# Conditioned normalised residual block followed by routed expert feed-forward with layer norm

A Trainium2 kernel in raw Bass, and a series of changes to it. Each change is traced through the code, then its result is given.

The kernel first turns a time value into per-channel scale and shift through small matrix layers, then runs two normalise, affine, SiLU and project blocks per sample, and then an expert feed-forward layer with GELU and a row normalisation. Every float32 operand of the large products is split into a high part made on `act` and a low part made on `dve` or `pool`, and `pe` sums three products of these parts in PSUM. After a start-up that handles sample 0 and the first block of sample 1, a loop of `STEPS + LAG` ticks on each compute engine works through one hidden tile per tick, with the blocks of the next sample and the row norm of the previous one interleaved. Expert weights arrive in pairs of tiles in the three slots of `stage`, and `wi_*`, `wo_*` and `g_*` rotate over two or three slots. Counting semaphores, raised as chunks, tiles or transfers finish, order all engines and DMAs.

## The inputs

The reference program's inputs, by name, type and shape:

~~~text
x: float32 [16, 512, 512]
condB_t: float32 [16]
itok_B_0_7: int32 [16]
L0_cond_W1: float32 [128, 512]
L0_cond_b1: float32 [512]
L0_cond_W2: float32 [512, 512]
L0_cond_b2: float32 [512]
L0_cond_Wsc: float32 [512, 512]
L0_cond_bsc: float32 [512]
L0_cond_Wsh: float32 [512, 512]
L0_cond_bsh: float32 [512]
L0_cond_gamma: float32 [512, 512]
L0_cond_beta: float32 [512, 512]
L0_cond_W_in: float32 [512, 512]
L0_cond_b_in: float32 [512]
L0_cond_W_out: float32 [512, 512]
L0_cond_b_out: float32 [512]
L1_cond_Wi: float32 [8, 512, 2048]
L1_cond_bi: float32 [8, 2048]
L1_cond_Wo: float32 [8, 2048, 512]
L1_cond_bo: float32 [8, 512]
L1_cond_gamma: float32 [8, 512]
L1_cond_beta: float32 [8, 512]
~~~

## The kernel

This version passes the check below.

~~~python
from contextlib import ExitStack
import numpy as np
import concourse.bass as bass
from concourse import mybir
P = 128
F32 = mybir.dt.float32
F32R = mybir.dt.float32r
I32 = mybir.dt.int32
ACT = mybir.ActivationFunctionType
ALU = mybir.AluOpType
REDUCE_ADD = bass.bass_isa.ReduceOp.add
B, S, D = 16, 512, 512
EMB = 128
EXPERTS, HID = 8, 2048
DC = D // P
ST = S // P
HT = HID // P
STEPS = B * HT
PAIRS = STEPS // 2
FIRST_PAIR = 2
LAG = 2
EPS_A = 1e-5
EPS_B = 1e-12
B1, B2, BSC, BSH, BIN, BOUT = (i * DC for i in range(6))
TURN_1 = 6.28125
TURN_2 = round((2 * np.pi - TURN_1) * 2**20) / 2**20
TURN_3 = float(2 * np.pi - TURN_1 - TURN_2)
ROUND = float(3 << 22)
PI_BELOW = 3.1415925
X_STATS, X_CENTRE, X_AFFINE, X_SILU, X_SPLIT, W_IN_AT = -3, -2, -1, 0, 1, 2
A_CENTRE, A_AFFINE, A_SILU, A_SPLIT, W_OUT_AT = 7, 8, 9, 10, 11
R_BIAS, R_EVAC, R_STATS, R_CENTRE, R_OUT = 0, 2, 6, 9, 11
TURN_AT = {2: (0, 1), 3: (1, 6), 4: (6, 11), 5: (11, 16)}
BLOCK = 32
QUADS = [(h, s) for h in range(P // BLOCK) for s in range(P // BLOCK)]
TURN = [0, 2, 1] + list(range(3, 2 * B))
H_BEFORE = {n: n - 1 for n in range(4, 2 * B)} | {1: 0, 3: 1}
def turn_of(b, which):
    return TURN[2 * b + which]
def block_a_due(k, at, tiles=1, first=2):
    for m in range(tiles):
        b, rest = divmod(k - at - m, HT)
        if rest == 0 and first <= b + 1 < B:
            yield b + 1, m
def last_norm_due(k, at):
    b, rest = divmod(k - at, HT)
    if rest == 0 and 0 <= b - 1 < B - 1:
        yield b - 1
def const_columns():
    half = EMB // 2
    step = np.float32(-np.log(10000.0) / (half - 1))
    freq = np.exp((np.arange(half, dtype=np.float32) * step).astype(np.float64)).astype(np.float32)
    turns = np.repeat(np.float32([0.0, 0.25]), half)
    radians = np.repeat(np.float32([0.0, np.pi / 2]), half)
    return np.stack([np.concatenate([freq, freq]), turns, radians], axis=1).astype(np.float32)
def build(nc, xT, t, itok, consts, small, W1, W2, Wsc, Wsh, gammaT, betaT, W_in, W_out,
          expert_w, expert_bi, expert_rows, y):
    ctx = ExitStack()
    with ctx:
        def sb(name, shape, dt=F32):
            return ctx.enter_context(nc.sbuf_tensor(name, shape, dt))
        def ps(name):
            return ctx.enter_context(nc.psum_tensor(name, [P, 512], F32))
        def sem(name):
            return ctx.enter_context(nc.semaphore(name))
        gamma_sb = sb("gamma_sb", [P, DC, S])
        beta_sb = sb("beta_sb", [P, DC, S])
        w_hi = [sb(f"w{n}_hi", [P, DC, D], F32R) for n in range(2)]
        w_lo = [sb(f"w{n}_lo", [P, DC, D], F32R) for n in range(2)]
        x_sb = [sb(f"x{n}", [P, DC, S]) for n in range(2)]
        work = sb("work", [P, DC, S])
        h_hi = sb("h_hi", [P, DC, S], F32R)
        h_lo = sb("h_lo", [P, DC, S], F32R)
        x2_hi = [sb(f"x2_hi{n}", [P, DC, S], F32R) for n in range(2)]
        x2_lo = [sb(f"x2_lo{n}", [P, DC, S], F32R) for n in range(2)]
        NSTAGE = 3
        stage = sb("stage", [P, NSTAGE, 2, 2, 512])
        NWI, NWO = 2, 3
        wi_hi = sb("wi_hi", [P, NWI, DC, P], F32R)
        wi_lo = sb("wi_lo", [P, NWI, DC, P], F32R)
        wo_hi = sb("wo_hi", [P, NWO, D], F32R)
        wo_lo = sb("wo_lo", [P, NWO, D], F32R)
        g_sb = sb("g_sb", [P, 2, S])
        NG = 3
        g_hi = sb("g_hi", [P, NG, S], F32R)
        g_lo = sb("g_lo", [P, NG, S], F32R)
        x2_turned = sb("x2_turned", [P, ST, D])
        r_sb = sb("r_sb", [P, ST, D])
        rows = sb("rows", [P, 3, D])
        bi_sb = sb("bi_sb", [P, 2, HT])
        cc = sb("cc", [P, 3])
        table_use = sb("table_use", [P, 1])
        small_sb = sb("small_sb", [P, 6 * DC])
        idx = sb("idx", [1, B], I32)
        t_sb = sb("t_sb", [P, B])
        enc = sb("enc", [P, 4, B])
        enc_sin = sb("enc_sin", [P, B])
        m1 = sb("m1", [P, DC, BLOCK])
        m2 = sb("m2", [P, DC, BLOCK])
        mlp_turned = [sb(f"mlp_turned{n}", [P, DC, BLOCK]) for n in range(3)]
        scale_sb = sb("scale_sb", [P, DC, B])
        shift_sb = sb("shift_sb", [P, DC, B])
        bn = sb("bn", [P, DC, 6])
        mv = sb("mv", [P, 2, 2])
        st_sum = sb("st_sum", [P, 2])
        st_tmp = sb("st_tmp", [P, 3])
        neg_mean_all = sb("neg_mean", [P, 4])
        rstd_all = sb("rstd", [P, 4])
        minus_half = sb("minus_half", [P, ST])
        bn_r = sb("bn_r", [P, ST, 6])
        mv_r = sb("mv_r", [P, ST, 2])
        ve_r = sb("ve_r", [P, ST])
        rstd_r = sb("rstd_r", [P, ST])
        w1_raw = g_sb[:, 0, :]
        w2_raw, wsc_raw, wsh_raw = (
            stage[:, n].rearrange("p a b n -> p (a b) n") for n in range(3))
        w_raw = [r_sb, x2_turned]
        out_acc = [ps(f"out_acc{n}") for n in range(ST)]
        hid_ps = [ps(f"hid_ps{n}") for n in range(2)]
        blk_ps = [ps(f"blk_ps{n}") for n in range(2)]
        ld_small, ld_t, ld_w1, ld_w2, ld_wsc, ld_wsh = (
            sem(f"ld_{n}") for n in ("small", "t", "w1", "w2", "wsc", "wsh"))
        ld_affine = [sem(f"ld_affine{c}") for c in range(DC)]
        ld_w_in = [sem(f"ld_w_in{c}") for c in range(DC)]
        ld_w_out = sem("ld_w_out")
        ld_x = [sem("ld_x0"), sem("ld_x1")]
        ld_stage = [sem(f"ld_stage{n}") for n in range(NSTAGE)]
        ld_bi = [sem("ld_bi0"), sem("ld_bi1")]
        ld_rows = sem("ld_rows")
        st_y = sem("st_y")
        s_enc = sem("s_enc")
        s_sin = sem("s_sin")
        s_mm1, s_mm2, s_mmsc, s_mmsh = (sem(f"s_mm{n}") for n in ("1", "2", "sc", "sh"))
        s_m1, s_m2, s_cond = sem("s_m1"), sem("s_m2"), sem("s_cond")
        s_pad = sem("s_pad")
        s_mturn = sem("s_mturn")
        s_whi, s_wlo = sem("s_whi"), sem("s_wlo")
        s_half = sem("s_half")
        s_bn = sem("s_bn")
        s_mv = sem("s_mv")
        s_pool = sem("s_pool")
        s_stat = sem("s_stat")
        s_cen, s_aff = sem("s_cen"), sem("s_aff")
        s_silu, s_hhi = sem("s_silu"), sem("s_hhi")
        s_hlo = sem("s_hlo")
        s_blk = sem("s_blk")
        s_a = sem("s_a")
        s_x2 = sem("s_x2")
        s_x2hi, s_x2lo = sem("s_x2hi"), sem("s_x2lo")
        s_wihi, s_wilo, s_wohi, s_wolo = (sem(f"s_{n}") for n in ("wihi", "wilo", "wohi", "wolo"))
        s_up = sem("s_up")
        s_gelu = sem("s_gelu")
        s_ghi, s_glo = sem("s_ghi"), sem("s_glo")
        s_down = sem("s_down")
        s_acc = sem("s_acc")
        s_turn = sem("s_turn")
        s_rbias = sem("s_rbias")
        s_r, s_rbn, s_rmv, s_rcen, s_rout = (sem(f"s_r{n}") for n in ("", "bn", "mv", "cen", "out"))
        s_rve, s_rstd = sem("s_rve"), sem("s_rstd")
        ticks = range(STEPS + LAG)
        def work_of(b, which):
            return r_sb if (b, which) == (1, 0) else work
        def neg_mean(b, which):
            return neg_mean_all[:, 2 * (b % 2) + which:2 * (b % 2) + which + 1]
        def rstd(b, which):
            return rstd_all[:, 2 * (b % 2) + which:2 * (b % 2) + which + 1]
        def a_of(b):
            return r_sb if b == 1 else work
        def h_of(b, which):
            return (x2_hi[1], x2_lo[1]) if (b, which) == (1, 0) else (h_hi, h_lo)
        def block_bank(b, which, m):
            if b == 0:
                return out_acc[m]
            if (b, which) == (1, 0):
                return (blk_ps + hid_ps)[m]
            return blk_ps[m % 2]
        block = ctx.enter_context(nc.Block())
        @block.sync
        def _(sp):
            chunked = "(c p) n -> p c n"
            sp.dma_start(t_sb[:, :], t.partition_broadcast(P)).then_inc(ld_t, 16)
            sp.dma_start(cc[:, :], consts).then_inc(ld_t, 16)
            sp.dma_start(w1_raw, W1).then_inc(ld_w1, 16)
            sp.dma_start(small_sb[:, :], small).then_inc(ld_small, 16)
            sp.dma_start(idx[:, :], itok.rearrange("(a b) -> a b", a=1)).then_inc(ld_small, 16)
            def load_whole(dst, src, done):
                sp.dma_start(dst[:, :, :], src.rearrange(chunked, p=P)).then_inc(done, 16)
            load_whole(w2_raw, W2, ld_w2)
            load_whole(x_sb[0], xT[0], ld_x[0])
            load_whole(wsc_raw, Wsc, ld_wsc)
            load_whole(wsh_raw, Wsh, ld_wsh)
            for c in range(DC):
                for dst, src, done in ((gamma_sb, gammaT, ld_affine), (beta_sb, betaT, ld_affine),
                                       (w_raw[0], W_in, ld_w_in)):
                    sp.dma_start(dst[:, c, :], src[c * P:(c + 1) * P, :]).then_inc(done[c], 16)
            load_whole(x_sb[1], xT[1], ld_x[1])
            load_whole(w_raw[1], W_out, ld_w_out)
            sp.wait_ge(ld_small, 32)
            def load_x(b):
                sp.wait_ge(s_turn, len(QUADS) * (b - 1))
                sp.dma_start(x_sb[b % 2][:, :, :], xT[b].rearrange(chunked, p=P)) \
                  .then_inc(ld_x[b % 2], 16)
            def load_pair(p, expert):
                slot = p % NSTAGE
                if p < NSTAGE:
                    sp.wait_ge((s_mm2, s_mmsc, s_mmsh)[p], 1)
                else:
                    sp.wait_ge(s_wolo, 2 * (p - NSTAGE) + 2)
                src = expert_w[bass.ds(expert, 1), p % (HT // 2)].rearrange("e p n -> p (e n)")
                sp.dma_start(stage[:, slot].rearrange("p a b n -> p (a b n)"), src) \
                  .then_inc(ld_stage[slot], 16)
            def load_bi(b, expert):
                if b >= 2:
                    sp.wait_ge(s_ghi, HT * (b - 1))
                sp.dma_start(bi_sb[:, b % 2, :], expert_bi[bass.ds(expert, 1)]
                             .rearrange("e p n -> p (e n)")).then_inc(ld_bi[b % 2], 16)
            def load_rows(b, expert):
                if b >= 1:
                    sp.wait_ge(s_rout, ST * b)
                sp.dma_start(rows[:, :, :].rearrange("p a n -> p (a n)"),
                             expert_rows[bass.ds(expert, 1), :].to_broadcast([P, 3 * D])) \
                  .then_inc(ld_rows, 16)
            def store_y(b):
                sp.wait_ge(s_rout, ST * (b + 1))
                sp.dma_start(y[b].rearrange("(s p) n -> p s n", p=P), r_sb[:, :, :]) \
                  .then_inc(st_y, 16)
            expert = sp.value_load(idx[0:1, 0:1], min_val=0, max_val=EXPERTS - 1)
            per = HT // 2
            load_bi(0, expert)
            for b in range(B):
                for j in range(per):
                    load_pair(per * b + j, expert)
                    if j == 0 and b >= 1:
                        if b >= 2:
                            store_y(b - 2)
                        load_rows(b - 1, row_expert)
                    if j == 4 and b + 2 < B:
                        load_x(b + 2)
                row_expert = expert
                if b + 1 < B:
                    expert = sp.value_load(idx[0:1, b + 1:b + 2], min_val=0, max_val=EXPERTS - 1)
                    load_bi(b + 1, expert)
            store_y(B - 2)
            load_rows(B - 1, row_expert)
            for s in range(ST):
                sp.wait_ge(s_rout, ST * (B - 1) + s + 1)
                sp.dma_start(y[B - 1, s * P:(s + 1) * P, :], r_sb[:, s, :]).then_inc(st_y, 16)
            sp.wait_ge(st_y, 16 * (B - 1 + ST))
        @block.tensor
        def _(pe):
            def layer(bank, src, w):
                for c in range(DC):
                    last = pe.matmul(bank[0:BLOCK, :], src[:, c, :], w[:, c, :],
                                     start=(c == 0), stop=(c == DC - 1))
                return last
            pe.wait_ge(ld_w1, 16)
            pe.wait_ge(s_sin, 1)
            for m in range(DC):
                last = pe.matmul(blk_ps[0][:, m * B:(m + 1) * B], w1_raw[:, m * P:(m + 1) * P],
                                 enc_sin[:, :], start=True, stop=True)
            last.then_inc(s_mm1, 1)
            pe.wait_ge(ld_w2, 16)
            pe.wait_ge(s_pad, 1)
            pe.wait_ge(s_m1, DC)
            layer(blk_ps[1], m1, w2_raw).then_inc(s_mm2, 1)
            pe.wait_ge(s_m2, 1)
            pe.wait_ge(ld_wsc, 16)
            layer(hid_ps[0], m2, wsc_raw).then_inc(s_mmsc, 1)
            pe.wait_ge(ld_wsh, 16)
            layer(hid_ps[1], m2, wsh_raw).then_inc(s_mmsh, 1)
            def three(dst, w, xs, start=False, stop=False):
                for i, (wp, xp) in enumerate(((0, 0), (0, 1), (1, 0))):
                    last = pe.matmul(dst, w[wp], xs[xp], start=start and i == 0, stop=stop and i == 2)
                return last
            def block_products(b, which, m, c):
                cols = slice(m * P, (m + 1) * P)
                hi, lo = h_of(b, which)
                return three(block_bank(b, which, m)[:, :],
                             (w_hi[which][:, c, cols], w_lo[which][:, c, cols]),
                             (hi[:, c, :], lo[:, c, :]), start=(c == 0), stop=(c == DC - 1))
            def first_block(b, which):
                if b == 1:
                    pe.wait_ge(s_cond, 2)
                order = [(m, c) for c in range(DC // 2) for m in range(DC)] + \
                        [(m, c) for m in range(DC) for c in range(DC // 2, DC)]
                for m, c in order:
                    if m == 0:
                        pe.wait_ge(s_wlo, DC * which + c + 1)
                        pe.wait_ge(s_hlo, DC * turn_of(b, which) + c + 1)
                    last = block_products(b, which, m, c)
                    if c == DC - 1:
                        last.then_inc(s_blk, 1)
            def block_tile(b, which, m):
                if m >= 2:
                    pe.wait_ge(s_x2 if which else s_a, DC * b + m - 1)
                elif which:
                    pe.wait_ge(s_a, DC * b + m + 3)
                else:
                    pe.wait_ge(s_x2, DC * (b - 1) + m + 3)
                for c in range(DC):
                    if m == 0:
                        pe.wait_ge(s_hlo, DC * turn_of(b, which) + c + 1)
                    last = block_products(b, which, m, c)
                last.then_inc(s_blk, 1)
            def up(k):
                b, i = divmod(k, HT)
                pe.wait_ge(s_wilo, k + 1)
                if k < 2:
                    pe.wait_ge(s_a, 2 * DC)
                else:
                    pe.wait_ge(s_ghi, k - 1)
                for c in range(DC):
                    if i == 0:
                        pe.wait_ge(s_x2lo, DC * b + c + 1)
                    last = three(hid_ps[k % 2][:, :], (wi_hi[:, k % NWI, c, :], wi_lo[:, k % NWI, c, :]),
                                 (x2_hi[b % 2][:, c, :], x2_lo[b % 2][:, c, :]),
                                 start=(c == 0), stop=(c == DC - 1))
                last.then_inc(s_up, 1)
            def down(k, tiles=range(ST)):
                b, i = divmod(k, HT)
                pe.wait_ge(s_wolo, k + 1)
                pe.wait_ge(s_glo, k + 1)
                for s in tiles:
                    if i == 0 and b >= 1:
                        pe.wait_ge(s_r, ST * (b - 1) + s + 1)
                    cols = slice(s * P, (s + 1) * P)
                    last = three(out_acc[s][:, :], (g_hi[:, k % NG, cols], g_lo[:, k % NG, cols]),
                                 (wo_hi[:, k % NWO, :], wo_lo[:, k % NWO, :]),
                                 start=(i == 0), stop=(i == HT - 1))
                    if i == HT - 1 and s < ST - 1:
                        last.then_inc(s_acc, 1)
                return last
            first_block(0, 0)
            first_block(1, 0)
            first_block(0, 1)
            for k in ticks:
                for b, m in block_a_due(k, W_IN_AT, DC):
                    block_tile(b, 0, m)
                for b, m in block_a_due(k, W_OUT_AT, DC, first=1):
                    block_tile(b, 1, m)
                if 0 <= k < STEPS:
                    up(k)
                if 0 <= k - LAG < STEPS - LAG:
                    down(k - LAG).then_inc(s_down, 1)
            for s in range(ST):
                for k in range(STEPS - LAG, STEPS):
                    last = down(k, [s])
            last.then_inc(s_down, LAG)
        @block.scalar
        def _(act):
            def copy(out, in_):
                return act.activation(out, in_, ACT.Copy)
            def load_table(function):
                act.activation(table_use[:, :], cc[:, 0:1], function)
            act.wait_ge(s_enc, 8)
            act.activation(enc_sin[:, :], enc[:, 3, :], ACT.Sin).then_inc(s_sin, 1)
            load_table(ACT.Silu)
            act.wait_ge(ld_small, 32)
            act.wait_ge(s_mm1, 1)
            for m in range(DC):
                act.activation(m1[:, m, 0:B], blk_ps[0][:, m * B:(m + 1) * B], ACT.Silu,
                               bias=small_sb[:, B1 + m:B1 + m + 1]).then_inc(s_m1, 1)
            def w_hi_part(n, c):
                act.wait_ge(ld_w_out if n else ld_w_in[c], 16)
                copy(w_hi[n][:, c, :], w_raw[n][:, c, :]).then_inc(s_whi, 1)
            def wi_hi_part(k):
                slot = k // 2 % NSTAGE
                act.wait_ge(ld_stage[slot], 16 * (k // 2 // NSTAGE + 1))
                if k >= NWI:
                    act.wait_ge(s_up, k - NWI + 1)
                copy(wi_hi[:, k % NWI].rearrange("p c n -> p (c n)"), stage[:, slot, k % 2, 0, :]) \
                    .then_inc(s_wihi, 1)
            def wo_hi_part(k):
                slot = k // 2 % NSTAGE
                if k >= NWO:
                    act.wait_ge(s_down, k - NWO + 1)
                copy(wo_hi[:, k % NWO, :], stage[:, slot, k % 2, 1, :]).then_inc(s_wohi, 1)
            def gelu(k):
                b, i = divmod(k, HT)
                if i == 0:
                    act.wait_ge(ld_bi[b % 2], 16 * (b // 2 + 1))
                act.wait_ge(s_up, k + 1)
                if k >= 2:
                    act.wait_ge(s_glo, k - 1)
                act.activation(g_sb[:, k % 2, :], hid_ps[k % 2][:, :], ACT.Gelu,
                               bias=bi_sb[:, b % 2, i:i + 1]).then_inc(s_gelu, 1)
                if k >= NG:
                    act.wait_ge(s_down, k - NG + 1)
                act.activation(g_hi[:, k % NG, :], hid_ps[k % 2][:, :], ACT.Gelu,
                               bias=bi_sb[:, b % 2, i:i + 1]).then_inc(s_ghi, 1)
            def silu(b, which, c):
                at = work_of(b, which)[:, c, :]
                act.wait_ge(s_aff, DC * turn_of(b, which) + c + 1)
                act.activation(at, at, ACT.Silu, scale=scale_sb[:, c, b:b + 1],
                               bias=shift_sb[:, c, b:b + 1]).then_inc(s_silu, 1)
            def h_hi_part(b, which, c):
                n = 2 * b + which
                if n in H_BEFORE:
                    act.wait_ge(s_blk, DC * (TURN[H_BEFORE[n]] + 1))
                act.wait_ge(s_silu, DC * turn_of(b, which) + c + 1)
                copy(h_of(b, which)[0][:, c, :], work_of(b, which)[:, c, :]).then_inc(s_hhi, 1)
            def a_evac(b, m):
                act.wait_ge(s_blk, DC * turn_of(b, 0) + m + 1)
                act.activation(a_of(b)[:, m, :], block_bank(b, 0, m)[:, :], ACT.Identity,
                               bias=small_sb[:, BIN + m:BIN + m + 1]).then_inc(s_a, 1)
            def x2_hi_part(b, m):
                if m == 0 and b >= 2:
                    act.wait_ge(s_up, HT * (b - 1))
                act.wait_ge(s_x2, DC * b + m + 1)
                copy(x2_hi[b % 2][:, m, :], x_sb[b % 2][:, m, :]).then_inc(s_x2hi, 1)
            def norm_end(b, which, chunks=range(DC)):
                for c in chunks:
                    silu(b, which, c)
                    h_hi_part(b, which, c)
            for c in range(DC - 1):
                w_hi_part(0, c)
            act.wait_ge(s_cond, 2)
            norm_end(0, 0, [0])
            w_hi_part(0, DC - 1)
            norm_end(0, 0, range(1, DC))
            for c in range(DC):
                w_hi_part(1, c)
            norm_end(1, 0, range(DC // 2))
            for m in range(DC):
                a_evac(0, m)
            norm_end(1, 0, range(DC // 2, DC))
            for k in range(FIRST_PAIR):
                wi_hi_part(k)
                wo_hi_part(k)
            norm_end(0, 1)
            for m in range(DC):
                a_evac(1, m)
            for m in range(DC):
                x2_hi_part(0, m)
            load_table(ACT.Gelu)
            for k in ticks:
                if 0 <= k - 1 < STEPS:
                    gelu(k - 1)
                if FIRST_PAIR <= k + 1 < STEPS:
                    wi_hi_part(k + 1)
                if FIRST_PAIR <= k < STEPS:
                    wo_hi_part(k)
                for b, m in block_a_due(k, W_OUT_AT, DC, first=1):
                    x2_hi_part(b, m)
                for which, (silu_at, split_at) in enumerate(((X_SILU, X_SPLIT), (A_SILU, A_SPLIT))):
                    for b, _ in block_a_due(k, silu_at, first=2 - which):
                        for c in range(DC):
                            silu(b, which, c)
                    for b, _ in block_a_due(k, split_at, first=2 - which):
                        for c in range(DC):
                            h_hi_part(b, which, c)
                for b, m in block_a_due(k, W_IN_AT, DC):
                    a_evac(b, m)
        @block.vector
        def _(dve):
            def lo_part(out, full, hi):
                return dve.tensor_tensor(out, full, hi.bitcast(F32), ALU.subtract)
            def stats(b, which, m):
                turn = turn_of(b, which)
                if which == 0:
                    dve.wait_ge(ld_x[b % 2], 16 * (b // 2 + 1))
                else:
                    dve.wait_ge(s_a, DC * b + m + 1)
                if turn >= 1:
                    dve.wait_ge(s_mv, turn)
                src = a_of(b) if which else x_sb[b % 2]
                dve.bn_stats(bn[:, m, :], src[:, m, :]).then_inc(s_bn, 1)
                if m == DC - 1:
                    dve.wait_ge(s_bn, DC * (turn + 1))
                    dve.bn_aggr(mv[:, which, :], bn[:, :, :]).then_inc(s_mv, 1)
            def centre(b, which, c):
                dve.wait_ge(s_stat, turn_of(b, which) + 1)
                if (b, which) == (0, 0):
                    dve.wait_ge(ld_affine[c], 32)
                elif (b, which) == (1, 0):
                    dve.wait_ge(s_wlo, DC)
                else:
                    dve.wait_ge(s_hlo, DC * turn_of(b, which))
                src = a_of(b) if which else x_sb[b % 2]
                dve.scalar_tensor_tensor(out=work_of(b, which)[:, c, :], in0=src[:, c, :],
                                         scalar=neg_mean(b, which),
                                         in1=gamma_sb[:, c, :], op0=ALU.add, op1=ALU.mult) \
                   .then_inc(s_cen, 1)
            def affine(b, which, c):
                at = work_of(b, which)[:, c, :]
                dve.wait_ge(s_cen, DC * turn_of(b, which) + c + 1)
                dve.scalar_tensor_tensor(out=at, in0=at, scalar=rstd(b, which),
                                         in1=beta_sb[:, c, :], op0=ALU.mult, op1=ALU.add) \
                   .then_inc(s_aff, 1)
            def h_lo_part(b, which, c):
                hi, lo = h_of(b, which)
                dve.wait_ge(s_hhi, DC * turn_of(b, which) + c + 1)
                lo_part(lo[:, c, :], work_of(b, which)[:, c, :], hi[:, c, :]).then_inc(s_hlo, 1)
            def x2_evac(b, m):
                dve.wait_ge(s_blk, DC * turn_of(b, 1) + m + 1)
                xm = x_sb[b % 2][:, m, :]
                bank = block_bank(b, 1, m)
                dve.scalar_tensor_tensor(out=xm, in0=bank[:, :],
                                         scalar=small_sb[:, BOUT + m:BOUT + m + 1], in1=xm,
                                         op0=ALU.add, op1=ALU.add).then_inc(s_x2, 1)
            def x2_lo_part(b, m):
                dve.wait_ge(s_x2hi, DC * b + m + 1)
                lo_part(x2_lo[b % 2][:, m, :], x_sb[b % 2][:, m, :], x2_hi[b % 2][:, m, :]) \
                    .then_inc(s_x2lo, 1)
            def turn(b, q):
                h, s = QUADS[q]
                if q == 0 and b >= 1:
                    dve.wait_ge(s_r, ST * b)
                quad = lambda t, n: t[BLOCK * n:BLOCK * (n + 1)]
                src = quad(x_sb[b % 2], h).rearrange("p c (t q j) -> p c t q j", q=P // BLOCK, j=BLOCK)
                dst = quad(x2_turned, s).rearrange("p t (c q j) -> p c t q j", q=P // BLOCK, j=BLOCK)
                dve.transpose(dst[:, :, :, h, :], src[:, :, :, s, :]).then_inc(s_turn, 1)
            def r_bias(b, s):
                dve.wait_ge(ld_rows, 16 * (b + 1))
                dve.wait_ge(s_turn, len(QUADS) * (b + 1))
                dve.tensor_tensor(x2_turned[:, s, :], x2_turned[:, s, :], rows[:, 0, :], ALU.add) \
                   .then_inc(s_rbias, 1)
            def gelu_lo_part(k):
                dve.wait_ge(s_ghi, k + 1)
                lo_part(g_lo[:, k % NG, :], g_sb[:, k % 2, :], g_hi[:, k % NG, :]).then_inc(s_glo, 1)
            def wi_lo_part(k):
                dve.wait_ge(s_wihi, k + 1)
                if k == FIRST_PAIR:
                    dve.wait_ge(s_wilo, k)
                lo_part(wi_lo[:, k % NWI].rearrange("p c n -> p (c n)"),
                        stage[:, k // 2 % NSTAGE, k % 2, 0, :],
                        wi_hi[:, k % NWI].rearrange("p c n -> p (c n)")).then_inc(s_wilo, 1)
            def wo_lo_part(k):
                dve.wait_ge(s_wohi, k + 1)
                if k == FIRST_PAIR:
                    dve.wait_ge(s_wolo, k)
                lo_part(wo_lo[:, k % NWO, :], stage[:, k // 2 % NSTAGE, k % 2, 1, :],
                        wo_hi[:, k % NWO, :]).then_inc(s_wolo, 1)
            def r_evac(b, s):
                if b >= 1:
                    dve.wait_ge(st_y, 16 * b)
                dve.wait_ge(s_rbias, ST * b + s + 1)
                if s < ST - 1:
                    dve.wait_ge(s_acc, (ST - 1) * b + s + 1)
                else:
                    dve.wait_ge(s_down, HT * (b + 1))
                dve.tensor_tensor(r_sb[:, s, :], out_acc[s][:, :], x2_turned[:, s, :], ALU.add) \
                   .then_inc(s_r, 1)
            def r_stats(b, s):
                dve.wait_ge(s_r, ST * b + s + 1)
                dve.bn_stats(bn_r[:, s, :], r_sb[:, s, :]).then_inc(s_rbn, 1)
            def r_mean_var(b, s):
                dve.wait_ge(s_rbn, ST * b + s + 1)
                dve.bn_aggr(mv_r[:, s, :], bn_r[:, s, :]).then_inc(s_rmv, 1)
            def r_centre(b, s):
                dve.wait_ge(s_rmv, ST * b + s + 1)
                dve.scalar_tensor_tensor(out=r_sb[:, s, :], in0=r_sb[:, s, :],
                                         scalar=mv_r[:, s, 0:1], in1=rows[:, 1, :],
                                         op0=ALU.subtract, op1=ALU.mult).then_inc(s_rcen, 1)
            def r_out(b, s):
                dve.wait_ge(s_rstd, ST * b + s + 1 if b == B - 1 else ST * (b + 1))
                dve.wait_ge(s_rcen, ST * b + s + 1)
                dve.scalar_tensor_tensor(out=r_sb[:, s, :], in0=r_sb[:, s, :],
                                         scalar=rstd_r[:, s:s + 1], in1=rows[:, 2, :],
                                         op0=ALU.mult, op1=ALU.add).then_inc(s_rout, 1)
            dve.memset(minus_half[:, :], -0.5).then_inc(s_half, 1)
            dve.wait_ge(ld_t, 32)
            ang, tmp, turns, red = (enc[:, n, :] for n in range(4))
            dve.tensor_scalar(ang, t_sb[:, :], 5000.0, cc[:, 0:1], ALU.mult, ALU.mult).then_inc(s_enc, 1)
            dve.wait_ge(s_enc, 1)
            dve.tensor_scalar(tmp, ang, float(1 / (2 * np.pi)), cc[:, 1:2], ALU.mult, ALU.add) \
               .then_inc(s_enc, 1)
            dve.wait_ge(s_enc, 2)
            dve.tensor_scalar(turns, tmp, ROUND, ROUND, ALU.add, ALU.subtract).then_inc(s_enc, 1)
            for n, (part, src) in enumerate(((TURN_1, ang), (TURN_2, red), (TURN_3, red))):
                dve.wait_ge(s_enc, 3 + n)
                dve.scalar_tensor_tensor(out=red, in0=turns, scalar=-part, in1=src,
                                         op0=ALU.mult, op1=ALU.add).then_inc(s_enc, 1)
            dve.wait_ge(s_enc, 6)
            dve.tensor_scalar(tmp, red, cc[:, 2:3], PI_BELOW, ALU.add, ALU.min).then_inc(s_enc, 1)
            dve.wait_ge(s_enc, 7)
            dve.tensor_scalar(red, tmp, -PI_BELOW, None, ALU.max).then_inc(s_enc, 1)
            def layer_out(n, bank, done, out, bias_col):
                dve.wait_ge(done, 1)
                cols = out.shape[2]
                src = bank[0:BLOCK, :].rearrange("p (m q j) -> p m q j", q=P // BLOCK, j=BLOCK)
                for q in range(P // BLOCK):
                    dve.transpose(mlp_turned[n][BLOCK * q:BLOCK * (q + 1), :, :], src[:, :, q, :]) \
                       .then_inc(s_mturn, 1)
                dve.wait_ge(s_mturn, P // BLOCK * (n + 1))
                bias = small_sb[:, bias_col:bias_col + DC].unsqueeze(2).to_broadcast([P, DC, cols])
                return dve.tensor_tensor(out[:, :, :], mlp_turned[n][:, :, 0:cols], bias, ALU.add)
            def norm_middle(b, which, first=0, then=None):
                for c in range(DC + 1):
                    if first <= c < DC:
                        centre(b, which, c)
                        affine(b, which, c)
                    if then is not None and c == DC - 1:
                        for m in range(DC):
                            stats(*then, m)
                    if c >= 1:
                        h_lo_part(b, which, c - 1)
            for m in range(DC):
                stats(0, 0, m)
            dve.wait_ge(ld_small, 32)
            layer_out(0, blk_ps[1], s_mm2, m2, B2).then_inc(s_m2, 1)
            layer_out(1, hid_ps[0], s_mmsc, scale_sb, BSC).then_inc(s_cond, 1)
            centre(0, 0, 0)
            affine(0, 0, 0)
            layer_out(2, hid_ps[1], s_mmsh, shift_sb, BSH).then_inc(s_cond, 1)
            norm_middle(0, 0, first=1, then=(1, 0))
            norm_middle(1, 0, then=(0, 1))
            norm_middle(0, 1)
            for m in range(DC):
                stats(1, 1, m)
            for m in range(DC):
                x2_evac(0, m)
                if m >= 1:
                    x2_lo_part(0, m - 1)
            x2_lo_part(0, DC - 1)
            for k in ticks:
                for b in last_norm_due(k, R_EVAC):
                    for s in range(ST):
                        r_evac(b, s)
                if 0 <= k - 1 < STEPS:
                    gelu_lo_part(k - 1)
                if FIRST_PAIR <= k + 1 < STEPS:
                    wi_lo_part(k + 1)
                if FIRST_PAIR <= k < STEPS:
                    wo_lo_part(k)
                for b, m in block_a_due(k, W_OUT_AT, DC, first=1):
                    x2_evac(b, m)
                    x2_lo_part(b, m)
                for b, _ in block_a_due(k, X_STATS):
                    for m in range(DC):
                        stats(b, 0, m)
                for which, (centre_at, affine_at, split_at) in enumerate(
                        ((X_CENTRE, X_AFFINE, X_SPLIT), (A_CENTRE, A_AFFINE, A_SPLIT))):
                    for stage_at, stage_of in ((centre_at, centre), (affine_at, affine),
                                               (split_at, h_lo_part)):
                        for b, _ in block_a_due(k, stage_at, first=2 - which):
                            for c in range(DC):
                                stage_of(b, which, c)
                for b, m in block_a_due(k, W_IN_AT, DC):
                    stats(b, 1, m)
                if 0 <= k < STEPS and k % HT in TURN_AT:
                    for q in range(*TURN_AT[k % HT]):
                        turn(k // HT, q)
                for stage_at, stages in ((R_BIAS, (r_bias,)), (R_STATS, (r_stats, r_mean_var)),
                                         (R_CENTRE, (r_centre,)), (R_OUT, (r_out,))):
                    for b in last_norm_due(k, stage_at):
                        for stage_of in stages:
                            for s in range(ST):
                                stage_of(b, s)
                if k == STEPS - 1:
                    for s in range(ST):
                        r_bias(B - 1, s)
            for i in range(ST + 2):
                if i < ST:
                    r_evac(B - 1, i)
                    r_stats(B - 1, i)
                    r_mean_var(B - 1, i)
                if 1 <= i <= ST:
                    r_centre(B - 1, i - 1)
                if i >= 2:
                    r_out(B - 1, i - 2)
        @block.gpsimd
        def _(pool):
            done = 0
            def link(instruction):
                nonlocal done
                done += 1
                instruction.then_inc(s_pool, 1)
                pool.wait_ge(s_pool, done)
            def norm_stats(b, which):
                mean_p, var_p = mv[:, which, 0:1], mv[:, which, 1:2]
                total, dev, q, ve = st_sum[:, 0:1], st_tmp[:, 0:1], st_tmp[:, 1:2], st_tmp[:, 2:3]
                pool.wait_ge(s_mv, turn_of(b, which) + 1)
                link(pool.partition_all_reduce(total, mean_p, P, REDUCE_ADD))
                link(pool.tensor_scalar(neg_mean(b, which), total, -1.0 / P, 0.0,
                                        ALU.mult, ALU.add))
                link(pool.tensor_tensor(dev, mean_p, neg_mean(b, which), ALU.add))
                link(pool.tensor_tensor(q, dev, dev, ALU.mult))
                link(pool.tensor_tensor(dev, q, var_p, ALU.add))
                link(pool.partition_all_reduce(st_sum[:, 1:2], dev, P, REDUCE_ADD))
                link(pool.tensor_scalar(ve, st_sum[:, 1:2], 1.0 / P, EPS_A, ALU.mult, ALU.add))
                pool.tensor_tensor(rstd(b, which), ve, minus_half[:, 0:1], ALU.pow) \
                    .then_inc(s_stat, 1)
            def row_stats(b, s, n=1):
                pool.wait_ge(s_rmv, ST * b + s + n)
                pool.tensor_scalar(ve_r[:, s:s + n], mv_r[:, s:s + n, 1], 1.0, EPS_B, ALU.mult, ALU.add) \
                    .then_inc(s_rve, n)
                pool.wait_ge(s_rve, ST * b + s + n)
                pool.tensor_tensor(rstd_r[:, s:s + n], ve_r[:, s:s + n], minus_half[:, 0:n], ALU.pow) \
                    .then_inc(s_rstd, n)
            def lo_part(out, full, hi):
                return pool.tensor_tensor(out, full, hi.bitcast(F32), ALU.subtract)
            def w_lo_part(n, c):
                pool.wait_ge(s_whi, DC * n + c + 1)
                lo_part(w_lo[n][:, c, :], w_raw[n][:, c, :], w_hi[n][:, c, :]).then_inc(s_wlo, 1)
            pool.memset(m1[:, :, B:], 0.0).then_inc(s_pad, 1)
            pool.wait_ge(s_half, 1)
            norm_stats(0, 0)
            for c in range(DC):
                w_lo_part(0, c)
            norm_stats(1, 0)
            for c in range(DC):
                w_lo_part(1, c)
            norm_stats(0, 1)
            for k in range(FIRST_PAIR):
                pool.wait_ge(s_wihi, k + 1)
                lo_part(wi_lo[:, k % NWI].rearrange("p c n -> p (c n)"),
                        stage[:, 0, k, 0, :],
                        wi_hi[:, k % NWI].rearrange("p c n -> p (c n)")).then_inc(s_wilo, 1)
                pool.wait_ge(s_wohi, k + 1)
                lo_part(wo_lo[:, k % NWO, :], stage[:, 0, k, 1, :], wo_hi[:, k % NWO, :]) \
                    .then_inc(s_wolo, 1)
            norm_stats(1, 1)
            for k in ticks:
                for b, _ in block_a_due(k, X_STATS):
                    norm_stats(b, 0)
                for b, _ in block_a_due(k, A_CENTRE):
                    norm_stats(b, 1)
                for b in last_norm_due(k, R_STATS):
                    row_stats(b, 0, ST)
            for s in range(ST):
                row_stats(B - 1, s)
def pack_experts(Wi, Wo):
    wi = Wi.reshape(EXPERTS, DC, P, HT, P).transpose(0, 3, 2, 1, 4).reshape(EXPERTS, HT, P, D)
    wo = Wo.reshape(EXPERTS, HT, P, D)
    both = np.concatenate([wi, wo], axis=3).reshape(EXPERTS, HT // 2, 2, P, 2 * D)
    return np.ascontiguousarray(both.transpose(0, 1, 3, 2, 4).reshape(EXPERTS, HT // 2, P, 4 * D))
def kernel(**inputs):
    import concourse.bacc as bacc
    from concourse.bass_utils import run_bass_kernel_spmd
    a = {name: np.asarray(value) for name, value in inputs.items()}
    A = {name[8:]: value for name, value in a.items() if name.startswith("L0_cond_")}
    E = {name[8:]: value for name, value in a.items() if name.startswith("L1_cond_")}
    def columns(v):
        return v.reshape(-1, P).T
    arrays = {
        "xT": a["x"].transpose(0, 2, 1),
        "t": a["condB_t"],
        "itok": a["itok_B_0_7"],
        "consts": const_columns(),
        "small": np.concatenate([columns(A[n]) for n in ("b1", "b2", "bsc", "bsh", "b_in", "b_out")],
                                axis=1),
        "W1": A["W1"], "W2": A["W2"], "Wsc": A["Wsc"], "Wsh": A["Wsh"],
        "gammaT": A["gamma"].T, "betaT": A["beta"].T,
        "W_in": A["W_in"], "W_out": A["W_out"],
        "expert_w": pack_experts(E["Wi"], E["Wo"]),
        "expert_bi": E["bi"].reshape(EXPERTS, HT, P).transpose(0, 2, 1),
        "expert_rows": np.concatenate([E["bo"], E["gamma"], E["beta"]], axis=1),
    }
    arrays = {f"in_{name}": np.ascontiguousarray(value) for name, value in arrays.items()}
    nc = bacc.Bacc("TRN2", target_bir_lowering=False, num_devices=1)
    args = {name[3:]: nc.dram_tensor(name, value.shape, mybir.dt.from_np(value.dtype),
                                     kind="ExternalInput").ap() for name, value in arrays.items()}
    args["y"] = nc.dram_tensor("out_y", (B, S, D), F32, kind="ExternalOutput").ap()
    build(nc, **args)
    result = run_bass_kernel_spmd(nc, [arrays], core_ids=[0])
    return result.results[0]["out_y"]
~~~

## The check

Each version is built for the chip and then run in the instruction-level simulator with its race detector on. The run must end, and the outputs must be finite and agree with the reference within bounds. A version can fail by a data race (a PSUM bank conflict among them), a semaphore race, a deadlock, NaN or inf, wrong values, a read of memory that it has not written, or a refusal by the build. The simulator fills memory that was never written with NaN and refuses most reads of bytes that still belong to an earlier tile.

## Change 1, to the kernel above

~~~diff
--- before.py
+++ after.py
@@ -520,8 +520,6 @@
                 lo_part(g_lo[:, k % NG, :], g_sb[:, k % 2, :], g_hi[:, k % NG, :]).then_inc(s_glo, 1)
             def wi_lo_part(k):
                 dve.wait_ge(s_wihi, k + 1)
-                if k == FIRST_PAIR:
-                    dve.wait_ge(s_wilo, k)
                 lo_part(wi_lo[:, k % NWI].rearrange("p c n -> p (c n)"),
                         stage[:, k // 2 % NSTAGE, k % 2, 0, :],
                         wi_hi[:, k % NWI].rearrange("p c n -> p (c n)")).then_inc(s_wilo, 1)
~~~

The wait on `s_wilo` that `wi_lo_part` makes on `dve` at `k == FIRST_PAIR` is removed. Two things are to be checked: whether the `pool` increments of `s_wilo` for the first two tiles are ordered before the first `dve` increment by some other wait, and whether `up(k)` passing `s_wilo >= k + 1` implies that tile `k` of `wi_lo` is written.

`pool` splits tiles 0 and 1 in the order `wi_lo`, `wo_lo`, `wi_lo`, `wo_lo`, raising `s_wilo` to 1 and to 2. The first `dve` increment is `wi_lo_part(2)` in tick 1. Its wait for `s_wihi` at 3 leads to `wi_hi_part(2)`, which waits for `s_up` at `k - NWI + 1` = 1, hence to `up(0)`, which waited for `s_wilo` at 1. `gelu_lo_part(0)`, ahead of it in the queue, leads through `s_ghi` and `s_up` to the same 1. The next `pool` signal that `dve` awaits is `s_wolo` at 2, in `wo_lo_part(2)` at tick 2, which is behind `wi_lo_part(2)`. So the first `pool` increment is ordered before `dve`, and the second is not.

`up(1)` waits for `s_wilo` at 2, and `wi_lo_part(2)` is ordered after `up(0)` but not after that wait. The count can go to 1 by `pool` and then to 2 by `dve`, which has written tile 2 into slot 0. `up(1)` then passes with `wi_lo` slot 1 not yet written by `pool`. The count no longer says which tile is finished, which is a semaphore race.

Verdict: it fails with a semaphore race.

Result: the version failed with a semaphore race.

~~~text
SemaphoreRace: DVE (I-14060) increments semaphore 153:s_wilo from 2 to 3 and is not ordered after PE (I-1458)'s wait for it >= 2, which can be met by Pool (I-18394) (incremented it to 2) and also by this update: on hardware the wait may pass after either.
~~~

## Change 2, to the kernel above

~~~diff
--- before.py
+++ after.py
@@ -605,6 +605,8 @@
             layer_out(2, hid_ps[1], s_mmsh, shift_sb, BSH).then_inc(s_cond, 1)
             norm_middle(0, 0, first=1, then=(1, 0))
             norm_middle(1, 0, then=(0, 1))
+            for k in range(NWI):
+                wi_lo_part(k)
             norm_middle(0, 1)
             for m in range(DC):
                 stats(1, 1, m)
~~~

Two `wi_lo_part` calls, for `k` of 0 and 1, are added on `dve` between `norm_middle(1, 0, then=(0, 1))` and `norm_middle(0, 1)`, and the `pool` code is left as it is. Two things are to be checked: whether each slot of `wi_lo` has a single writer or ordered writers at those tiles, and whether `s_wilo` counts each finished tile once for `up(k)`.

The new `wi_lo_part(0)` on `dve` writes `wi_lo` slot 0 after `s_wihi` reaches 1. The `pool` loop `for k in range(FIRST_PAIR)` writes the same 512 columns after the same count, so `wi_hi_part(0)` releases both. The last `dve` work that `pool` has waited for is the `bn_aggr` of `stats(0, 1, DC - 1)`, through `s_mv` at 3 in `norm_stats(0, 1)`. After that `bn_aggr`, `dve` issues `h_lo_part(1, 0, 2)`, `h_lo_part(1, 0, 3)` and only then `wi_lo_part(0)`. In the other direction, `dve` waits for `s_stat` at 3 in `centre(0, 1, 0)`, behind both new calls. Neither write of slot 0 is ordered against the other, which is a data race; slot 1 is the same.

`s_wilo` also takes four increments for two tiles, so `up(2)` could pass its wait for 3 before `wi_lo_part(2)` has written. The double write is met first, because `up(0)` still awaits `s_x2lo`, filled after `norm_middle(0, 1)`. The two writers store the same difference, so on a chip the harm would come from the counts.

Verdict: it fails with a data race.

Result: the version failed with a data race.

~~~text
RaceCondition: Single-core race (core 0)
WRITE(wi_lo) without proper synchronization with prior op WRITE(wi_lo) which is DVE instruction #64, but this WRITE is only synchronized with DVE instructions through #61.
Prior Instruction I-14000 : DVE TensorTensor wait:S[s_wihi]>=1 out=[dt.float32r@wi_lo_set:[[1024, 128], [1, 512]]] in=[dt.float32@stage_set:[[6144, 128], [1, 512]], dt.float32@wi_hi_set:[[1024, 128], [1, 512]]] op=AluOpType.subtract  update:S[s_wilo]++1
Current Instruction I-18395 :  PL TensorTensor wait:S[s_wihi]>=1 out=[dt.float32r@wi_lo_set:[[1024, 128], [1, 512]]] in=[dt.float32@stage_set:[[6144, 128], [1, 512]], dt.float32@wi_hi_set:[[1024, 128], [1, 512]]] op=AluOpType.subtract  update:S[s_wilo]++1
~~~

## Change 3, to the kernel above

~~~diff
--- before.py
+++ after.py
@@ -527,8 +527,6 @@
                         wi_hi[:, k % NWI].rearrange("p c n -> p (c n)")).then_inc(s_wilo, 1)
             def wo_lo_part(k):
                 dve.wait_ge(s_wohi, k + 1)
-                if k == FIRST_PAIR:
-                    dve.wait_ge(s_wolo, k)
                 lo_part(wo_lo[:, k % NWO, :], stage[:, k // 2 % NSTAGE, k % 2, 1, :],
                         wo_hi[:, k % NWO, :]).then_inc(s_wolo, 1)
             def r_evac(b, s):
~~~

The wait on `s_wolo` that `wo_lo_part` makes on `dve` at `k == FIRST_PAIR` is removed. Two things are to be checked: whether `load_pair` overwrites a `stage` slot only after both of its `wo_lo` splits have read it, and whether another wait orders the last `pool` increment of `s_wolo` before the first `dve` one.

`load_pair(3)` refills slot 0 of `stage` after `sp.wait_ge(s_wolo, 2 * (p - NSTAGE) + 2)`, a wait for 2. The counts 1 and 2 are meant to be the `pool` splits that read `stage[:, 0, 0, 1, :]` and `stage[:, 0, 1, 1, :]`. `sp` comes to this wait right after `load_pair(2)`, which needs only `s_mmsh` at 1.

The first `dve` increment is `wo_lo_part(2)` in tick 2. Its wait for `s_wohi` at 3 leads to `wo_hi_part(2)`, which has no `s_down` wait because 2 is below `NWO`. Ahead of it, `wi_lo_part(2)` waited for `s_wilo` at 2. `pool` issues `wi_lo` 0, `wo_lo` 0, `wi_lo` 1, `wo_lo` 1, so that covers the first `s_wolo` increment and not the second. `gelu_lo_part(1)` leads through `s_up` at 2 to the same `s_wilo` count, and `s_stat` at 4 is awaited only in tick 7.

So `s_wolo` can go to 1 by `pool` and to 2 by `dve`. `sp` then passes and overwrites slot 0 while `pool` has still to read tile 1: a semaphore race.

Verdict: it fails with a semaphore race.

Result: the version failed with a semaphore race.

~~~text
SemaphoreRace: DVE (I-14067) increments semaphore 155:s_wolo from 2 to 3 and is not ordered after SP (I-18958)'s wait for it >= 2, which can be met by Pool (I-18396) (incremented it to 2) and also by this update: on hardware the wait may pass after either.
~~~
